# A change to a kernel

A Trainium2 kernel in raw Bass. Each change is traced through the code before it is run; then its result is given, and at the end why.

## The inputs

From the reference program:

~~~python
kernel_name = 'mk_conv_preact_d4_conv_nchw128_r4_c3ca42'
~~~

The reference program's inputs, by name, type and shape:

~~~text
x: float32 [4, 32, 16, 16]
L0_conv_w1: float32 [8, 32]
L0_conv_b1: float32 [8]
L0_conv_bn_gamma: float32 [8]
L0_conv_bn_beta: float32 [8]
L0_conv_bn_mean: float32 [8]
L0_conv_bn_var: float32 [8]
L0_conv_w2: float32 [49, 8]
L0_conv_b2: float32 [49]
L1_conv_conv1_w: float32 [32, 32, 3, 3]
L1_conv_conv1_b: float32 [32]
L1_conv_bn1_g: float32 [32]
L1_conv_bn1_b: float32 [32]
L1_conv_bn1_m: float32 [32]
L1_conv_bn1_v: float32 [32]
L1_conv_off_w: float32 [18, 32, 3, 3]
L1_conv_off_b: float32 [18]
L1_conv_dconv_w: float32 [32, 32, 3, 3]
L1_conv_dconv_b: float32 [32]
L1_conv_bn2_g: float32 [32]
L1_conv_bn2_b: float32 [32]
L1_conv_bn2_m: float32 [32]
L1_conv_bn2_v: float32 [32]
L2_conv_w_d: float32 [5, 32, 32, 1, 9]
L2_conv_w_u: float32 [5, 32, 32, 1, 9]
L2_conv_w_r: float32 [5, 32, 32, 9, 1]
L2_conv_w_l: float32 [5, 32, 32, 9, 1]
L3_conv_gn_weight: float32 [32]
L3_conv_gn_bias: float32 [32]
L3_conv_w1: float32 [64, 32]
L3_conv_b1: float32 [64]
L3_conv_w2: float32 [32, 64]
L3_conv_b2: float32 [32]
~~~

## The kernel

This version passes the check below. Parts that the changes do not touch are left out, as marked.

~~~python
from contextlib import ExitStack
import concourse.bass as bass
from concourse import mybir
F32 = mybir.dt.float32
BF16 = mybir.dt.bfloat16
ALU = mybir.AluOpType
ACT = mybir.ActivationFunctionType
AX = mybir.AxisListType
B, C, H, W = 4, 32, 16, 16
P = B * C
HW = H * W
Q = 32
RANK = 8
K7 = 7
FILTERS = RANK + 1
HALO7 = 8 + K7 - 1
ROWS7 = 11
UNITS7 = 5
HID_BANKS = (1, 2, 0, 1)
TAPS = 9
PAD = H + 2
OFFS = 2 * TAPS * B
NB = 3
STEPS = 20
LANE = 4 * H
DOTS = 4
ROUND = 12582912.0
KNN = 9
LINE = 128
LINES = 2
G = LINES * B
PARTS3 = 3 * KNN * B
SPAN = LINE * LINES
KB = KNN * B
TRIO = 3
VAR, GAMMA, BIAS, MEAN, BETA = (NB * i for i in range(5))
W1R = 5 * NB
GN_W, GN_B, FFN_B2, FFN_B1, EPS, OFF_B = (W1R + RANK * B + i for i in range(6))
NPAR = OFF_B + OFFS
C_AVG, C_PAIR, C_NORM, C_DOTS = 0, P, 2 * P, 2 * P + B
C_BASE = C_DOTS + DOTS * DOTS * B
C_IOTA = C_BASE + 2 * OFFS
NCST = C_IOTA + 16
CB_EYE, CB_NEG, CB_COUNT, CB_TAP, CB_ONE = 0, LINE, 2 * LINE, 2 * LINE + KNN * B, 2 * LINE + KNN * (B + G)
NCB = CB_ONE + LINE
W_OFF, W_DEF = 0, TAPS * OFFS
NW1 = W_DEF + TAPS * P
WARM = (9, 17, 9, 13, 1, 4)
SHIFT_BANK = 3
COLUMN_BANK = 2
HAT_GROUPS = ((0, 1), (1, 2), (2, 4), (4, 7), (7, 9))
OWN_GROUPS = 1
PAIRED_TAPS = 2
POOL_UNITS = {(6, 1)}
VECTOR_DRAINS = {27, 33, 35}
HAT_AT = {4: 2, 8: 3, 16: 4}
EARLY_STEPS = 4
BORDERS = 3
NT_ROWS = 2 * Q + B
SHIFTS = (1, PAD - 1, PAD, PAD + 1)
NEAR, FAR = 4, 4
NT_BANK, DOTS_BANK, RANK_BANK = 7, 5, 6
SPARE = TRIO * P
HALVES = (slice(0, P), slice(P, HW))
TURN_BANK = (0, 4)
IMAGE_BANK = 4
Z_BANKS = ((6, 7), (0, 1))
SUM_BANKS, SCALE_BANK = (6, 7), 2
H_BANKS, Y_BANKS = ((0, 1), (2, 3)), (4, 5)
def pieces(step):
    r = H // 2 ** (5 - step % 5)
    if step // 5 % 2:
        r = (H - r) % H
    return [(r, 0, H - r)] + ([(0, H - r, r)] if r else [])
def updates(steps):
    return sum(len(pieces(n)) for n in range(steps))
def build(nc, x_d, par_d, ident_d, taps_d, wconv_d, wa_d, wb_d, wc_d, cst_d, sel_d, sel0_d, cb_d, out_d):
    with ExitStack() as ctx:
        def sb(name, shape, dt=F32):
            return ctx.enter_context(nc.sbuf_tensor(name, shape, dt))
        def sem(name):
            return ctx.enter_context(nc.semaphore(name))
        def view(ap, *dims):
            return bass.AP(ap.tensor, ap.offset, [list(ap.ap[0])] + [list(d) for d in dims])
        ps = ctx.enter_context(nc.psum_tensor("ps", [P, 8, 512], F32))
# ... lines 86 to 149 left out
        sim = sb("sim", [P, LINES * KB + NEAR * B])
        ex = sb("ex", [P, LINES * KB])
        above = sb("above", [P, KNN - 1, LINES * KB], BF16)
        wf = sb("wf", [P, LINES, KNN, B])
        den = sb("den", [P, LINES * B])
        rden = sb("rden", [P, LINES, B])
        rdenx = sb("rdenx", [P, LINES, P])
        rb = sb("rb", [P, HW])
        prodt = sb("prodt", [P, LINES, KNN, P])
        sumt = sb("sumt", [P, LINES, TRIO, P])
        gn = sb("gn", [P, 12])
        gnout = sb("gnout", [P, HW])
        enh = sb("enh", [P, HW])
        hff = sb("hff", [P, 2, HW])
        xg = sb("xg", [P, HW])
        xe = sb("xe", [P, HW])
        y = sb("y", [P, HW])
        x_loaded, par_loaded, ident_loaded = sem("x_loaded"), sem("par_loaded"), sem("ident_loaded")
        taps_loaded, late_taps_loaded, sel0_loaded = sem("taps_loaded"), sem("late_taps_loaded"), sem("sel0_loaded")
        wa_loaded, band_zeroed, band_loaded = sem("wa_loaded"), sem("band_zeroed"), sem("band_loaded")
        cst_loaded, wc_loaded, stored = sem("cst_loaded"), sem("wc_loaded"), sem("stored")
        v_step, a_step, g_step = sem("v_step"), sem("a_step"), sem("g_step")
        bn_std, zeros_ready = sem("bn_std"), sem("zeros_ready")
        bn_ready, borders_zeroed = sem("bn_ready"), sem("borders_zeroed")
        var_ready, std_ready = sem("var_ready"), sem("std_ready")
        g0_ready, g0_turned, g0t_ready = sem("g0_ready"), sem("g0_turned"), sem("g0t_ready")
        f_done, f_ready, fparts_ready = sem("f_done"), sem("f_ready"), sem("fparts_ready")
        hid_done, hid_ready, filt_done = sem("hid_done"), sem("hid_ready"), sem("filt_done")
        prod0_ready, fold0_ready, sum0_ready = sem("prod0_ready"), sem("fold0_ready"), sem("sum0_ready")
        g1_ready, g1_laid = sem("g1_ready"), sem("g1_laid")
        conv_done, a1_ready = sem("conv_done"), sem("a1_ready")
        a1_left, a1_right, off_done = sem("a1_left"), sem("a1_right"), sem("off_done")
        base_ready = sem("base_ready")
        mixed_done, mixed_ready = sem("mixed_done"), sem("mixed_ready")
        pos_ready, own_hats_ready, dist_ready = sem("pos_ready"), sem("own_hats_ready"), sem("dist_ready")
        early_doubled = sem("early_doubled")
        absd_ready, hats_ready = sem("absd_ready"), sem("hats_ready")
        prod_v, prod_g = sem("prod_v"), sem("prod_g")
        turned, drained_a, drained_v = sem("turned"), sem("drained_a"), sem("drained_v")
        sampled, r1_ready = sem("sampled"), sem("r1_ready")
        g2_ready = sem("g2_ready")
        g1_shifted, columns_turned = sem("g1_shifted"), sem("columns_turned")
        y_laid = (sem("pair0_laid"), sem("pair1_laid"))
        z_done, band_doubled = sem("z_done"), sem("band_doubled")
        pair_updated = (sem("pair0_updated"), sem("pair1_updated"))
        rows_turned, image_turned = sem("rows_turned"), sem("image_turned")
        g3x_ready, absl_ready = sem("g3x_ready"), sem("absl_ready")
        fills_ready, lapw_ready = sem("fills_ready"), sem("lapw_ready")
        g3_ready, g3p_ready, sq_ready, map_v = sem("g3_ready"), sem("g3p_ready"), sem("sq_ready"), sem("map_v")
        g3c_ready, avg_done, avx_ready, lap_done = sem("g3c_ready"), sem("avg_done"), sem("avx_ready"), sem("lap_done")
        norms_done, norms0_ready, norms_turned = sem("norms_done"), sem("norms0_ready"), sem("norms_turned")
        dots_done, dots0_ready, dots_turned = sem("dots_done"), sem("dots0_ready"), sem("dots_turned")
        mm_ready, kn_ready = sem("mm_ready"), sem("kn_ready")
        nn_ready, rec_ready = sem("nn_ready"), sem("rec_ready")
        sim_ready, ex_ready, above_ready, rank_done = (
            sem("sim_ready"), sem("ex_ready"), sem("above_ready"), sem("rank_done"))
        gn_in, gn_paired, gn_std = sem("gn_in"), sem("gn_paired"), sem("gn_std")
        gn_ready, gnout_ready = sem("gn_ready"), sem("gnout_ready")
        wf_ready = sem("wf_ready")
        rden_ready, rdenx_ready, r_spread, rb_ready = (
            sem("rden_ready"), sem("rdenx_ready"), sem("r_spread"), sem("rb_ready"))
        p3_ready, sum_g, acc3_done = sem("p3_ready"), sem("sum_g"), sem("acc3_done")
        enh_ready, h_done, h_a, h_v = sem("enh_ready"), sem("h_done"), sem("h_a"), sem("h_v")
        ffn_done, xe_ready, y_ready = sem("ffn_done"), sem("xe_ready"), sem("y_ready")
        def group_of(k):
            return next(c for c, (k0, k1) in enumerate(HAT_GROUPS) if k0 <= k < k1)
        def hat_group(c):
            k0, k1 = HAT_GROUPS[c]
            return view(hats[:, 0, k0, 0, 0:1], (TAPS * 8 * 16, 2), (16, 8 * (k1 - k0)), (1, 16))
        def distances(c):
            k0, k1 = HAT_GROUPS[c]
            return (view(pos[:, 0, 8 * k0:8 * k0 + 1], (OFFS, 2), (1, 8 * (k1 - k0)), (0, 16)),
                    view(cst[:, C_IOTA:C_IOTA + 1], (0, 2), (0, 8 * (k1 - k0)), (1, 16)))
        def flat_group(c):
            k0, k1 = HAT_GROUPS[c]
            return view(hats[:, 0, k0, 0, 0:1], (TAPS * 8 * 16, 2), (1, 128 * (k1 - k0)))
        def turn_of(e):
            k, n = e // 4, e % 4
            return (k, n % 2, n // 2) if k < PAIRED_TAPS else (k, n // 2, n % 2)
        def turn_bank(e):
            return 1 + (e + 4) % 6
        def inner(padded):
            return padded[:, 1:1 + H, 1:1 + W]
        def rows(flat):
            return flat.rearrange("p (h w) -> p h w", w=W)
        g3v = g3p[:, :].rearrange("p (h w) -> p h w", w=PAD)
        block = ctx.enter_context(nc.Block())
        @block.sync
        def _(sp):
            sp.dma_start(x0[:, :], x_d).then_inc(x_loaded, 16)
            sp.dma_start(par[:, :], par_d).then_inc(par_loaded, 16)
            sp.dma_start(ident[:, :], ident_d).then_inc(ident_loaded, 16)
            sp.dma_start(taps7[:, 0:4, :, :], taps_d[:, 0:4, :, :]).then_inc(taps_loaded, 16)
            sp.dma_start(sel0[:, :], sel0_d).then_inc(sel0_loaded, 16)
            sp.dma_start(taps7[:, 4:FILTERS, :, :], taps_d[:, 4:FILTERS, :, :]).then_inc(late_taps_loaded, 16)
            sp.dma_start(cst[:, :], cst_d).then_inc(cst_loaded, 16)
            sp.dma_start(wconv[:, :], wconv_d).then_inc(wa_loaded, 16)
            sp.dma_start(wa[:, 0:W_DEF], wa_d[:, 0:W_DEF]).then_inc(wa_loaded, 16)
            sp.dma_start(wa[:, W_DEF:NW1], wa_d[:, W_DEF:NW1]).then_inc(wa_loaded, 16)
            for a in range(4):
                sp.dma_start(wband[Q * a:Q * a + Q, :, a:a + TAPS, :], wb_d).then_inc(band_loaded, 16)
            sp.dma_start(wc[:, :], wc_d).then_inc(wc_loaded, 16)
            sp.dma_start(cb[:, :], cb_d).then_inc(wc_loaded, 16)
            for n, pixels in enumerate(HALVES):
                sp.wait_ge(y_ready, n + 1)
                sp.dma_start(out_d[:, pixels], y[:, pixels]).then_inc(stored, 16)
            sp.wait_ge(stored, 32)
        @block.gpsimd
        def _(g):
            own = [0]
            def step(ins):
                own[0] += 1
                ins.then_inc(g_step, 1)
                g.wait_ge(g_step, own[0])
            g.memset(a1x[:, :, :], 0.0).then_inc(borders_zeroed, 1)
            g.wait_ge(prod0_ready, 1)
            step(g.tensor_tensor(part0[:, 1, :], part0[:, 0, :], prod0[:, 0, 0, :], ALU.add))
            g.wait_ge(prod0_ready, 2)
            step(g.tensor_tensor(part0[:, 2, :], part0[:, 1, :], prod0[:, 1, 0, :], ALU.add))
            step(g.tensor_tensor(part0[:, 3, :], part0[:, 2, :], prod0[:, 1, 1, :], ALU.add))
            g.wait_ge(fold0_ready, 1)
            g.tensor_tensor(part0[:, 5, :], part0[:, 3, :], part0[:, 4, :], ALU.add).then_inc(sum0_ready, 1)
            g.wait_ge(g1_ready, 1)
            g.wait_ge(cst_loaded, 16)
            g.wait_ge(par_loaded, 16)
            step(g.tensor_tensor(base[:, :, :], cst[:, C_BASE:C_BASE + 2 * OFFS].rearrange("p (a b) -> p a b", a=2),
                                 view(par[:, OFF_B:OFF_B + 1], (0, 2), (1, OFFS)), ALU.add))
            g.tensor_tensor(base0[:, :, :, :], view(base[:, 0, 0:1], (OFFS, 2), (1, 2 * B), (0, 16)),
                            view(cst[:, C_IOTA:C_IOTA + 1], (0, 2), (0, 2 * B), (1, 16)),
                            ALU.subtract).then_inc(base_ready, 1)
            g.wait_ge(base_ready, 1)
            for a in (1, 2):
                part = slice(Q * a, Q * a + Q)
                g.memset(wband[part, :, 0:a, :], 0.0).then_inc(band_zeroed, 1)
                g.memset(wband[part, :, a + TAPS:12, :], 0.0).then_inc(band_zeroed, 1)
            g.wait_ge(band_zeroed, 6)
            def multiply(k, half):
                g.wait_ge(hats_ready, group_of(k) - OWN_GROUPS + 1)
                g.wait_ge(turned, 4 * (k - 1))
                g.tensor_tensor(
                    st[:, k % 2, half, :, :].rearrange("p b (y x) -> p b y x", x=W),
                    view(hats[:, half, k, 0, 0:1], (16, B), (1, H), (0, W)),
                    view(hats[:, half, k, B, 0:1], (16, B), (0, H), (1, W)), ALU.mult).then_inc(prod_g, 1)
            for k, half in sorted(POOL_UNITS):
                multiply(k, half)
            g.wait_ge(band_loaded, 64)
            g.wait_ge(prod_g, len(POOL_UNITS))
            for n in range(EARLY_STEPS):
                g.tensor_scalar(wband[:, n, :, :], wband[:, n, :, :], 2.0, None, ALU.mult).then_inc(early_doubled, 1)
            g.wait_ge(early_doubled, EARLY_STEPS)
            g.memset(sim[:, LINES * KB:], 0.0).then_inc(fills_ready, 1)
            step(g.memset(norm32[:, :], 0.0))
            g.tensor_copy(norm32[:, 0:B], cst[:, C_NORM:C_NORM + B]).then_inc(fills_ready, 1)
            step(g.memset(lapw[:, :], 0.0))
            g.wait_ge(ident_loaded, 16)
            g.wait_ge(fills_ready, 2)
            step(g.tensor_scalar(neg[:, :], ident[0:B, 0:B], -1.0, None, ALU.mult))
            step(g.tensor_scalar(lapw[:, W:W + LINE], ident[:, :], 4.0 / C, None, ALU.mult))
            step(g.tensor_scalar(lapn[:, :], ident[:, :], -1.0 / C, None, ALU.mult))
            for to in (0, 2 * W):
                band = lapw[:, to:to + LINE]
                step(g.tensor_tensor(band, band, lapn[:, :], ALU.add))
            for n, (to, frm) in enumerate(((W + 1, 0), (W, 1))):
                band = view(lapw[:, to:to + 1], (W, 8), (1, W - 1))
                g.tensor_tensor(band, band, view(lapn[:, frm:frm + 1], (W, 8), (1, W - 1)),
                                ALU.add).then_inc(lapw_ready, 1)
                g.wait_ge(lapw_ready, n + 1)
            g.wait_ge(g3_ready, 1)
            g.tensor_copy(view(g3x[:, 1, 0:1], (17 * W, 2), (1, W)),
                          view(g3v[:, 2, 1:2], (13 * PAD, 2), (1, W))).then_inc(g3x_ready, 1)
            g.wait_ge(g3p_ready, 3)
            for dx in (0, 2):
                g.tensor_copy(rows(g3x[:, dx, :]), g3v[:, :, dx:dx + W]).then_inc(g3x_ready, 1)
            g.wait_ge(mm_ready, 4)
            step(g.tensor_scalar(df[:, 2, :], df[:, 0, :], mm[:, 1:2], mm[:, 3:4], ALU.add, ALU.mult))
            step(g.tensor_scalar(df[:, 2, :], df[:, 2, :], 7.0, ROUND, ALU.mult, ALU.add))
            g.tensor_scalar(kn[:, :], df[:, 2, :], -(ROUND - 1.0), float(KNN), ALU.add, ALU.min).then_inc(kn_ready, 1)
            g.wait_ge(gn_ready, 1)
            g.wait_ge(kn_ready, 1)
            g.tensor_scalar(rows(gnout[:, :]), g3v[:, 1:1 + H, 1:1 + W], gn[:, 3:4], par[:, GN_B:GN_B + 1],
                            ALU.mult, ALU.add).then_inc(gnout_ready, 1)
            g.wait_ge(gnout_ready, 1)
            g.tensor_tensor(xg[:, :], x3[:, :], gnout[:, :], ALU.add).then_inc(g_step, 1)
            own[0] += 1
            for half in range(2):
                g.wait_ge(p3_ready, 2 * half + 1)
                g.tensor_tensor(sumt[:, half, :, :], prodt[:, half, 0:TRIO, :], prodt[:, half, TRIO:2 * TRIO, :],
                                ALU.add).then_inc(sum_g, 1)
            g.wait_ge(g_step, own[0])
            for n, pixels in enumerate(HALVES):
                g.wait_ge(enh_ready, n + 1)
                g.tensor_tensor(xe[:, pixels], enh[:, pixels], xg[:, pixels], ALU.add).then_inc(xe_ready, 1)
        @block.scalar
        def _(a):
            def norm_std(n):
                a.wait_ge(var_ready, n + 1)
                a.activation(std[:, n:n + 1], mv[:, n, 1:2], ACT.Sqrt,
                             bias=par[:, EPS:EPS + 1]).then_inc(std_ready, 1)
            a.wait_ge(zeros_ready, 1)
            a.activation(std[:, 4:5], zeros[:, 0:1], ACT.Sqrt).then_inc(a_step, 1)
            a.wait_ge(par_loaded, 16)
            norm_std(0)
            a.activation(bnstd[:, :], par[:, VAR:VAR + NB], ACT.Sqrt,
                         bias=par[:, EPS:EPS + 1]).then_inc(bn_std, 1)
            def zero_edge(edge):
                a.activation(edge.rearrange("p n t c -> p n (t c)"), view(zeros[0:Q, 0:1], (0, STEPS), (1, 3 * C)),
                             ACT.Copy).then_inc(band_zeroed, 1)
            zero_edge(wband[0:Q, :, TAPS:12, :])
            a.wait_ge(bn_ready, 1)
            a.wait_ge(f_done, 1)
            a.activation(f0[:, :], ps[0:Q, 0, 0:HW], ACT.Relu, bias=bnshift[0:Q, 0:1],
                         scale=bnscale[0:Q, 0:1]).then_inc(f_ready, 1)
            a.activation(fparts[0:Q, :], ps[0:Q, 0, 0:HW], ACT.Relu, bias=bnshift[0:Q, 0:1],
                         scale=bnscale[0:Q, 0:1]).then_inc(f_ready, 1)
            for i in range(4):
                a.wait_ge(hid_done, i + 1)
                a.activation(hid[:, 2 * i:2 * i + 2, :].rearrange("p r n -> p (r n)"), ps[:, HID_BANKS[i], :],
                             ACT.Copy).then_inc(hid_ready, 1)
            zero_edge(wband[3 * Q:P, :, 0:3, :])
            norm_std(1)
            a.wait_ge(borders_zeroed, BORDERS)
            a.wait_ge(g1_shifted, 2)
            a.activation(g1x[:, 2:4, W:W + HW], ps[0:3 * C, SHIFT_BANK + 2:SHIFT_BANK + 4, 0:HW],
                         ACT.Copy).then_inc(g1_laid, 1)
            a.wait_ge(conv_done, 1)
            a.activation(a1x[:, 1, W:W + HW], ps[:, 0, 0:HW], ACT.Relu, bias=bnshift[:, 1:2],
                         scale=bnscale[:, 1:2]).then_inc(a1_ready, 1)
            a.wait_ge(a1_ready, 1)
            a.activation(rows(a1x[:, 2, W:W + HW])[:, :, 0:W - 1], rows(a1x[:, 1, W:W + HW])[:, :, 1:W],
                         ACT.Copy).then_inc(a1_left, 1)
            def hat(c):
                a.wait_ge(dist_ready, c + 1)
                a.activation(flat_group(c), flat_group(c), ACT.Abs).then_inc(absd_ready, 1)
                a.wait_ge(absd_ready, c - OWN_GROUPS + 1)
                a.activation(flat_group(c), flat_group(c), ACT.Relu, scale=-1.0, bias=1.0).then_inc(hats_ready, 1)
            for b in range(B):
                if b == 3:
                    hat(1)
                a.wait_ge(mixed_done, b + 1)
                a.activation(view(mixed[:, 0, TAPS * C * b:TAPS * C * b + 1], (TAPS * P, 2), (1, 8 * C)),
                             ps[:, 1 + b, :].rearrange("p (a b) -> p a b", a=2), ACT.Copy).then_inc(mixed_ready, 1)
            for e in range(4 * TAPS):
                if e == 2:
                    a.wait_ge(mixed_done, B + 1)
                    a.activation(view(mixed[:, 0, 8 * C:8 * C + 1], (TAPS * P, 2), (TAPS * C, B), (1, C)),
                                 ps[:, 0, 0:2 * P].rearrange("p (a b c) -> p a b c", a=2, b=B),
                                 ACT.Copy).then_inc(mixed_ready, 1)
                if e in HAT_AT:
                    hat(HAT_AT[e])
                if e in VECTOR_DRAINS:
                    continue
                k, kb, pair = turn_of(e)
                a.wait_ge(turned, e + 1)
                if k >= 2:
                    a.wait_ge(sampled, 2 * (k - 2) + kb + 1)
                a.activation(s[:, k % 2, kb, 2 * pair:2 * pair + 2, :], ps[:, turn_bank(e), :],
                             ACT.Copy).then_inc(drained_a, 1)
            a.wait_ge(sampled, 2 * TAPS)
            a.activation(r1[:, :], ps[:, 0, 0:HW], ACT.Relu, bias=bnshift[:, 2:3],
                         scale=bnscale[:, 2:3]).then_inc(r1_ready, 1)
            norm_std(2)
            a.wait_ge(band_zeroed, 6)
            a.wait_ge(band_loaded, 64)
            for n in range(EARLY_STEPS, STEPS):
                a.mul(wband[:, n, :, :], wband[:, n, :, :], 2.0).then_inc(band_doubled, 1)
            norm_std(3)
            a.wait_ge(g3_ready, 1)
            a.activation(rows(g3x[:, 1, W:W + HW]), g3v[:, 1:1 + H, 1:1 + W], ACT.Copy).then_inc(g3c_ready, 1)
            a.wait_ge(g3p_ready, 3)
            a.activation(maps[:, 0, :], g3p[:, :], ACT.Square).then_inc(sq_ready, 1)
            a.wait_ge(avg_done, 1)
            a.activation(avx[:, :], ps[:, 6, 0:LINES * B], ACT.Copy).then_inc(avx_ready, 1)
            a.wait_ge(norms_done, 1)
            a.activation(norms0[:, :], ps[0:3 * Q, NT_BANK, 0:PAD * W], ACT.Copy).then_inc(norms0_ready, 1)
            a.wait_ge(lap_done, 1)
            a.activation(df[:, 0, :], ps[0:B, RANK_BANK, HW:2 * HW], ACT.Abs).then_inc(absl_ready, 1)
            a.wait_ge(absl_ready, 1)
            a.activation(df[:, 1, :], df[:, 0, :], ACT.Copy, scale=-1.0).then_inc(absl_ready, 1)
            a.wait_ge(norms_turned, 1)
            a.activation(nn[:, :, :, :].rearrange("p l (y x) b -> p (l y) x b", x=3),
                         view(ps[:, NT_BANK, 0:1], (NT_ROWS, 3 * LINES), (Q, 3), (1, B)), ACT.Sqrt).then_inc(nn_ready, 1)
            a.wait_ge(dots_done, 1)
            a.activation(dots0[:, :, :].rearrange("p s n -> p (s n)"), ps[:, DOTS_BANK, :], ACT.Copy).then_inc(dots0_ready, 1)
            a.wait_ge(gn_paired, 1)
            a.activation(gn[:, 1:2], ps[:, 4, SPARE:SPARE + 1], ACT.Sqrt, bias=par[:, EPS:EPS + 1]).then_inc(gn_std, 1)
            a.wait_ge(sim_ready, 3)
            a.activation(ex[:, :], sim[:, 0:LINES * KB], ACT.Exp).then_inc(ex_ready, 1)
            a.wait_ge(rden_ready, 1)
            a.activation(rdenx[:, :, :].rearrange("p l (b c) -> p (l b) c", c=C),
                         view(rden[:, 0, 0:1], (1, LINES * B), (0, C)), ACT.Copy).then_inc(rdenx_ready, 1)
            a.wait_ge(r_spread, 1)
            a.activation(rb[:, :], ps[:, SCALE_BANK, 0:HW], ACT.Copy).then_inc(rb_ready, 1)
            for n, pixels in enumerate(HALVES):
                a.wait_ge(h_done, n + 1)
                a.activation(hff[:, 0, pixels], ps[:, H_BANKS[n][0], 0:P], ACT.Relu,
                             bias=par[:, FFN_B1:FFN_B1 + 1]).then_inc(h_a, 1)
        @block.vector
        def _(v):
            own = [0]
            def step(ins):
                own[0] += 1
                ins.then_inc(v_step, 1)
                v.wait_ge(v_step, own[0])
            def stats(n, image):
                step(v.bn_stats(st6[:, n, :], image))
                v.bn_aggr(mv[:, n, :], st6[:, n, :]).then_inc(var_ready, 1)
            def rstd_of(n):
                v.wait_ge(std_ready, n + 1)
                step(v.reciprocal(rstd[:, n:n + 1], std[:, n:n + 1]))
            def normed(n, out, image, signal):
                v.wait_ge(var_ready, n + 1)
                rstd_of(n)
                v.tensor_scalar(out, image, mv[:, n, 0:1], rstd[:, n:n + 1], ALU.subtract,
                                ALU.mult).then_inc(signal, 1)
            v.memset(zeros[:, :], 0.0).then_inc(zeros_ready, 1)
            v.memset(g1x[:, :, :], 0.0).then_inc(borders_zeroed, 1)
            v.memset(g1p[:, :, :], 0.0).then_inc(borders_zeroed, 1)
            v.wait_ge(x_loaded, 16)
            stats(0, x0[:, :])
            normed(0, g0[:, :], x0[:, :], g0_ready)
            v.wait_ge(par_loaded, 16)
            v.wait_ge(bn_std, 1)
            step(v.reciprocal(bnrec[:, :], bnstd[:, :]))
            step(v.tensor_tensor(bnscale[:, :], bnrec[:, :], par[:, GAMMA:GAMMA + NB], ALU.mult))
            step(v.tensor_tensor(bnt[:, :], par[:, BIAS:BIAS + NB], par[:, MEAN:MEAN + NB], ALU.subtract))
            step(v.tensor_tensor(bnrec[:, :], bnt[:, :], bnscale[:, :], ALU.mult))
            v.tensor_tensor(bnshift[:, :], bnrec[:, :], par[:, BETA:BETA + NB], ALU.add).then_inc(bn_ready, 1)
            v.wait_ge(g0_turned, 1)
            v.tensor_copy(g0t[:, :, :], ps[:, 2, 0:2 * P].rearrange("p (a b) -> p a b", a=2)).then_inc(g0t_ready, 1)
            v.wait_ge(f_ready, 2)
            step(v.tensor_tensor(fr0[:, 0, :], f0[:, :], fparts[0:Q, :], ALU.subtract))
            step(v.tensor_copy(fparts[Q:2 * Q, :], fr0[:, 0, :]))
            step(v.tensor_copy(fr0[:, 1, :], fparts[Q:2 * Q, :]))
            v.tensor_tensor(fparts[2 * Q:3 * Q, :], fr0[:, 0, :], fr0[:, 1, :],
                            ALU.subtract).then_inc(fparts_ready, 1)
            v.wait_ge(filt_done, 1)
            step(v.tensor_tensor(part0[:, 0, :], ps[:, 3, 0:HW], x0[:, :], ALU.add))
            v.wait_ge(hid_ready, 1)
            v.tensor_tensor(prod0[:, 0, 0, :], ps[:, 3, HW:2 * HW], hid[:, 0, :], ALU.mult).then_inc(prod0_ready, 1)
            for i in range(1, UNITS7):
                n = 2 if i < UNITS7 - 1 else 1
                v.wait_ge(filt_done, i + 1)
                v.wait_ge(hid_ready, min(i + 1, 4))
                v.tensor_tensor(prod0[:, i, 0:n, :], ps[:, 3 + i, 0:n * HW].rearrange("p (a b) -> p a b", a=n),
                                hid[:, 2 * i - 1:2 * i - 1 + n, :], ALU.mult).then_inc(prod0_ready, 1)
                if i == 2:
                    v.wait_ge(prod0_ready, 3)
                    v.tensor_tensor(part0[:, 4, :], prod0[:, 2, 0, :], prod0[:, 2, 1, :],
                                    ALU.add).then_inc(fold0_ready, 1)
            v.wait_ge(prod0_ready, UNITS7 - 1)
            step(v.tensor_tensor(part0[:, 6, :], prod0[:, 3, 0, :], prod0[:, 3, 1, :], ALU.add))
            v.wait_ge(prod0_ready, UNITS7)
            step(v.tensor_tensor(part0[:, 7, :], part0[:, 6, :], prod0[:, 4, 0, :], ALU.add))
            v.wait_ge(sum0_ready, 1)
            step(v.tensor_tensor(x1[:, :], part0[:, 7, :], part0[:, 5, :], ALU.add))
            stats(1, x1[:, :])
            v.wait_ge(borders_zeroed, BORDERS)
            normed(1, g1p[:, :, 1:1 + W], rows(x1[:, :]), g1_ready)
            v.wait_ge(g1_shifted, 1)
            v.tensor_copy(g1x[:, 0:2, W:W + HW], ps[0:3 * C, SHIFT_BANK:SHIFT_BANK + 2, 0:HW]).then_inc(g1_laid, 1)
            v.wait_ge(a1_ready, 1)
            v.tensor_copy(rows(a1x[:, 0, W:W + HW])[:, :, 1:W],
                          rows(a1x[:, 1, W:W + HW])[:, :, 0:W - 1]).then_inc(a1_right, 1)
            v.wait_ge(off_done, 1)
            v.wait_ge(base_ready, 1)
            v.tensor_tensor(hat_group(0), view(ps[:, 7, 0:1], (OFFS, 2), (1, 2 * B), (0, 16)),
                            base0[:, :, :, :], ALU.add).then_inc(dist_ready, 1)
            v.tensor_tensor(pos[:, :, :], ps[:, 7, 0:2 * OFFS].rearrange("p (a b) -> p a b", a=2),
                            base[:, :, :], ALU.add).then_inc(pos_ready, 1)
            def distance(c):
                dist, grid = distances(c)
                v.wait_ge(pos_ready, 1)
                v.tensor_tensor(hat_group(c), dist, grid, ALU.subtract).then_inc(dist_ready, 1)
            def own_hats(c):
                bits = flat_group(c).bitcast(mybir.dt.uint32)
                v.wait_ge(dist_ready, c + 1)
                step(v.tensor_scalar(bits, bits, 0x7FFFFFFF, None, ALU.bitwise_and))
                v.tensor_scalar(flat_group(c), flat_group(c), 1.0, 1.0, ALU.min,
                                ALU.subtract).then_inc(own_hats_ready, 1)
            def drain(e):
                k, kb, pair = turn_of(e)
                v.wait_ge(turned, e + 1)
                if k >= 2:
                    v.wait_ge(sampled, 2 * (k - 2) + kb + 1)
                v.tensor_copy(s[:, k % 2, kb, 2 * pair:2 * pair + 2, :],
                              ps[:, turn_bank(e), :].rearrange("p (a b) -> p a b", a=2)).then_inc(drained_v, 1)
            def multiply(k, half, low, count):
                c = group_of(k)
                v.wait_ge(*((own_hats_ready, c + 1) if c < OWN_GROUPS else (hats_ready, c - OWN_GROUPS + 1)))
                if k >= 2:
                    v.wait_ge(turned, 4 * (k - 1))
                v.tensor_tensor(
                    st[:, k % 2, half, low:low + count, :].rearrange("p b (y x) -> p b y x", x=W),
                    view(hats[:, half, k, low, 0:1], (16, count), (1, H), (0, W)),
                    view(hats[:, half, k, B + low, 0:1], (16, count), (0, H), (1, W)), ALU.mult).then_inc(prod_v, 1)
            own_hats(0)
            for k in range(PAIRED_TAPS):
                for pair in range(2):
                    for half in range(2):
                        multiply(k, half, 2 * pair, 2)
                    if k == 0:
                        distance(pair + 1)
            for k in range(PAIRED_TAPS, TAPS):
                if k == 2:
                    distance(3)
                if k == 4:
                    distance(4)
                for half in range(2):
                    if (k, half) not in POOL_UNITS:
                        multiply(k, half, 0, B)
                for e in sorted(VECTOR_DRAINS):
                    if e // 4 == k - 1:
                        drain(e)
            for e in sorted(VECTOR_DRAINS):
                if e // 4 == TAPS - 1:
                    drain(e)
            v.wait_ge(r1_ready, 1)
            step(v.tensor_tensor(x2[:, :], x1[:, :], r1[:, :], ALU.add))
            stats(2, x2[:, :])
            normed(2, g2[:, :], x2[:, :], g2_ready)
            for pair in range(2):
                v.wait_ge(columns_turned, pair + 1)
                v.tensor_copy(yt[:, 2 * pair:2 * pair + 2, :],
                              ps[:, COLUMN_BANK + 2 * pair:COLUMN_BANK + 2 * pair + 2, 0:LANE]).then_inc(y_laid[pair], 1)
            for n in range(STEPS):
                tens = yt if n < STEPS // 2 else ytb
                for pair in range(2):
                    v.wait_ge(z_done, 2 * n + pair + 1)
                    for frm, to, count in pieces(n):
                        lanes = view(tens[:, 2 * pair, to:to + 1], (H, 8), (1, count))
                        v.scalar_tensor_tensor(out=lanes, in0=view(ps[:, Z_BANKS[n >= STEPS // 2][pair], frm:frm + 1], (H, 8), (1, count)),
                                               scalar=0.0, in1=lanes, op0=ALU.max,
                                               op1=ALU.add).then_inc(pair_updated[pair], 1)
                if n == STEPS // 2 - 1:
                    for pair in range(2):
                        v.wait_ge(rows_turned, pair + 1)
                        v.tensor_copy(view(ytb[:, 2 * pair, 0:1], (4, Q), (1, 4)),
                                      view(ps[:, TURN_BANK[pair], 0:1], (1, Q), (512, 4))
                                      ).then_inc(y_laid[pair], 1)
            v.wait_ge(image_turned, 2)
            step(v.tensor_tensor(x3[:, :].rearrange("p (g i w) -> p g i w", i=4, w=W),
                                 view(ps[:, IMAGE_BANK, 0:1], (W, 4), (512, 4), (1, W)),
                                 x2[:, :].rearrange("p (g i w) -> p g i w", i=4, w=W), ALU.add))
            stats(3, x3[:, :])
            normed(3, g3v[:, 1:1 + H, 1:1 + W], rows(x3[:, :]), g3_ready)
            v.wait_ge(g3_ready, 1)
            v.tensor_copy(view(g3v[:, 0, 1:2], (17 * PAD, 2), (1, W)),
                          view(g3v[:, 2, 1:2], (13 * PAD, 2), (1, W))).then_inc(g3p_ready, 1)
            v.tensor_copy(view(g3v[:, 1, 0:1], (PAD, H), (17, 2)),
                          view(g3v[:, 1, 2:3], (PAD, H), (13, 2))).then_inc(g3p_ready, 1)
            v.tensor_copy(view(g3v[:, 0, 0:1], (17 * PAD, 2), (17, 2)),
                          view(g3v[:, 2, 2:3], (13 * PAD, 2), (13, 2))).then_inc(g3p_ready, 1)
            v.wait_ge(g3p_ready, 3)
            for m, off in enumerate(SHIFTS):
                v.tensor_tensor(maps[:, 1 + m, 0:324 - off], g3p[:, 0:324 - off], g3p[:, off:324],
                                ALU.mult).then_inc(map_v, 1)
            v.tensor_scalar(gn[:, 0:1], mv[:, 3, 1:2], rstd[:, 3:4], rstd[:, 3:4], ALU.mult,
                            ALU.mult).then_inc(gn_in, 1)
            for sign in range(2):
                v.wait_ge(absl_ready, sign + 1)
                v.tensor_reduce(mm[:, sign:sign + 1], df[:, sign, :], AX.X, ALU.max).then_inc(mm_ready, 1)
            v.wait_ge(mm_ready, 2)
            v.tensor_scalar(mm[:, 2:3], mm[:, 0:1], mm[:, 1:2], 1e-8, ALU.add, ALU.add).then_inc(mm_ready, 1)
            v.wait_ge(mm_ready, 3)
            v.reciprocal(mm[:, 3:4], mm[:, 2:3]).then_inc(mm_ready, 1)
            v.wait_ge(nn_ready, 1)
            step(v.tensor_scalar(nc_[:, :, :, :], nn[:, :, :, :], 1e-12, None, ALU.max))
            step(v.tensor_tensor(pr[:, :, :, :], nc_[:, :, :, :], view(nc_[:, 0, 4, 0:1], (KB, LINES), (0, KNN), (1, B)),
                                 ALU.mult))
            v.reciprocal(rec[:, :], pr[:, :, :, :].rearrange("p l k b -> p (l k b)")).then_inc(rec_ready, 1)
            v.wait_ge(rec_ready, 1)
            def some_k(tensor, k, count):
                return view(tensor[:, B * k:B * k + 1], (KB, LINES), (B, count), (1, B))
            v.tensor_tensor(some_k(sim, 4, 1), view(ps[:, NT_BANK, NT_ROWS + Q:NT_ROWS + Q + 1], (3 * NT_ROWS, LINES), (B, 1), (1, B)),
                            some_k(rec, 4, 1), ALU.mult).then_inc(sim_ready, 1)
            v.wait_ge(dots_turned, 1)
            v.tensor_tensor(some_k(sim, 5, DOTS), view(ps[:, 0, SPARE:SPARE + 1], (B, LINES), (512, DOTS), (1, B)),
                            some_k(rec, 5, DOTS), ALU.mult).then_inc(sim_ready, 1)
            v.tensor_tensor(some_k(sim, 0, DOTS), view(ps[:, 3, SPARE + 2 * B:SPARE + 2 * B + 1], (B, LINES), (-512, DOTS), (1, B)),
                            some_k(rec, 0, DOTS), ALU.mult).then_inc(sim_ready, 1)
            v.wait_ge(sim_ready, 3)
            v.wait_ge(fills_ready, 2)
            v.tensor_tensor(above[:, 0:NEAR, :], view(sim[:, B:B + 1], (B, NEAR), (1, LINES * KB)),
                            view(sim[:, 0:1], (0, NEAR), (1, LINES * KB)), ALU.is_gt).then_inc(above_ready, 1)
            v.tensor_tensor(view(above[:, NEAR, 0:1], (LINES * KB, FAR), (KB, LINES), (1, FAR * B)),
                            view(sim[:, B * (NEAR + 1):B * (NEAR + 1) + 1], (B, FAR), (KB, LINES), (1, FAR * B)),
                            view(sim[:, 0:1], (0, FAR), (KB, LINES), (1, FAR * B)), ALU.is_gt).then_inc(above_ready, 1)
            v.wait_ge(gn_std, 1)
            step(v.reciprocal(gn[:, 2:3], gn[:, 1:2]))
            v.tensor_tensor(gn[:, 3:4], gn[:, 2:3], par[:, GN_W:GN_W + 1], ALU.mult).then_inc(gn_ready, 1)
            v.wait_ge(ex_ready, 1)
            v.wait_ge(rank_done, 1)
            v.scalar_tensor_tensor(out=wf[:, :, :, :].rearrange("p l k b -> p (l k b)"), in0=ps[:, RANK_BANK, 0:LINES * KB],
                                   scalar=0.0, in1=ex[:, :], op0=ALU.is_lt, op1=ALU.mult).then_inc(wf_ready, 1)
            v.wait_ge(wf_ready, 1)
            def weigh(half, trio, count):
                v.tensor_tensor(view(prodt[:, half, TRIO * trio, 0:1], (TRIO * P, count), (C, TRIO * B), (1, C)),
                                view(ps[:, 3 * half + trio, 0:1], (512, count), (C, TRIO * B), (1, C)),
                                view(wf[:, half, TRIO * trio, 0:1], (TRIO * B, count), (1, TRIO * B), (0, C)),
                                ALU.mult).then_inc(p3_ready, 1)
            weigh(0, 0, 2)
            step(v.tensor_reduce(den[:, :], view(wf[:, 0, 0, 0:1], (KB, LINES), (1, B), (B, KNN)), AX.X, ALU.add))
            v.reciprocal(rden[:, :, :], den[:, :].rearrange("p (l b) -> p l b", b=B)).then_inc(rden_ready, 1)
            weigh(0, 2, 1)
            weigh(1, 0, 2)
            weigh(1, 2, 1)
            def scaled(n):
                v.wait_ge(acc3_done, n + 1)
                v.tensor_tensor(enh[:, HALVES[n]], ps[:, SUM_BANKS[n], 0:P], rb[:, HALVES[n]],
                                ALU.mult).then_inc(enh_ready, 1)
            def hidden_out(n):
                v.wait_ge(h_done, n + 1)
                v.tensor_scalar(hff[:, 1, HALVES[n]], ps[:, H_BANKS[n][1], 0:P], par[:, FFN_B1:FFN_B1 + 1], 0.0,
                                ALU.add, ALU.max).then_inc(h_v, 1)
            def result(n):
                v.wait_ge(xe_ready, n + 1)
                v.wait_ge(ffn_done, n + 1)
                v.scalar_tensor_tensor(out=y[:, HALVES[n]], in0=ps[:, Y_BANKS[n], 0:P], scalar=par[:, FFN_B2:FFN_B2 + 1],
                                       in1=xe[:, HALVES[n]], op0=ALU.add, op1=ALU.add).then_inc(y_ready, 1)
            v.wait_ge(rb_ready, 1)
            scaled(0)
            hidden_out(0)
            scaled(1)
            result(0)
            hidden_out(1)
            result(1)
        @block.tensor
        def _(t):
            def keep_warm(count, bank):
                for _ in range(count):
                    t.matmul(ps[:, bank, :], zeros[:, 0:P], zeros[:, :], start=True, stop=True)
            t.wait_ge(zeros_ready, 1)
            keep_warm(WARM[0], 7)
            t.wait_ge(ident_loaded, 16)
            t.wait_ge(par_loaded, 16)
            t.wait_ge(g0_ready, 1)
            for i in range(2):
                last = t.transpose(ps[:, 2, P * i:P * i + P], g0[:, P * i:P * i + P], ident[:, :])
            last.then_inc(g0_turned, 1)
            t.matmul(ps[0:Q, 0, 0:HW], par[:, W1R:W1R + RANK * B], g0[:, :], start=True,
                     stop=True).then_inc(f_done, 1)
            def filters(i):
                n = 2 if i < UNITS7 - 1 else 1
                out = ps[:, 3 + i, 0:n * HW].rearrange("p (r y x) -> p r y x", r=n, x=W)
                for half in range(2):
                    lo = 3 if half == 0 else 0
                    y0 = 0 if half == 0 else H - ROWS7
                    last = t.matmul(out[:, :, y0:y0 + ROWS7, :], g0t[:, half, :],
                                    taps7[:, 2 * i:2 * i + n, lo:lo + ROWS7, :],
                                    start=(half == 0), stop=(half == 1), skip_group_check=True)
                last.then_inc(filt_done, 1)
            def spread(i):
                if i == 3:
                    t.wait_ge(hid_ready, 1)
                for j in range(2):
                    r = 2 * i + j
                    last = t.matmul(ps[:, HID_BANKS[i], HW * j:HW * j + HW], sel0[:, P * r:P * r + P], fparts[:, :],
                                    start=True, stop=True)
                last.then_inc(hid_done, 1)
# ... lines 709 to 766 left out
            def drained(e):
                v_count = sum(d <= e for d in VECTOR_DRAINS)
                if e in VECTOR_DRAINS:
                    t.wait_ge(drained_v, v_count)
                else:
                    t.wait_ge(drained_a, e + 1 - v_count)
            def products_of(k, pair):
                if k < PAIRED_TAPS:
                    t.wait_ge(prod_v, 4 * k + 2 * pair + 2)
                    return
                done = [(i, h) for i in range(PAIRED_TAPS, k + 1) for h in range(2)]
                pool = sum(u in POOL_UNITS for u in done)
                t.wait_ge(prod_v, 4 * PAIRED_TAPS + len(done) - pool)
                if (k, 0) in POOL_UNITS or (k, 1) in POOL_UNITS:
                    t.wait_ge(prod_g, pool)
            def turn_hats(e):
                k, kb, pair = turn_of(e)
                products_of(k, pair)
                if 2 <= e < 6:
                    t.wait_ge(mixed_ready, e - 1)
                if e >= 6:
                    drained(e - 6)
                for i in range(2):
                    for half in range(2):
                        last = t.transpose(ps[:, turn_bank(e), HW * i + P * half:HW * i + P * half + P],
                                           st[:, k % 2, half, 2 * pair + i, P * kb:P * kb + P], ident[:, :])
                last.then_inc(turned, 1)
            def sample(k):
                for kb in range(2):
                    for e in range(4 * k, 4 * k + 4):
                        if turn_of(e)[1] == kb:
                            drained(e)
                    for b in range(B):
                        col = TAPS * C * b + C * k
                        last = t.matmul(ps[Q * b:Q * b + Q, 0, 0:HW], mixed[:, kb, col:col + C],
                                        s[:, k % 2, kb, b, :], start=(k == 0 and kb == 0),
                                        stop=(k == TAPS - 1 and kb == 1))
                    last.then_inc(sampled, 1)
# ... lines 805 to 815 left out
            def turn_rows(pair):
                t.wait_ge(pair_updated[pair], updates(STEPS // 2))
                for n in range(16):
                    j, i = n % 4, (n + n // 4) % 4
                    last = t.matmul(ps[Q * i:Q * i + Q, TURN_BANK[pair] + j, 0:Q],
                                    ident[Q * j:Q * j + Q, Q * j:Q * j + Q],
                                    view(yt[Q * j:Q * j + Q, 2 * pair, i:i + 1], (LANE, 2), (4, 4), (H, 4)),
                                    start=True, stop=True)
                last.then_inc(rows_turned, 1)
            def turn_image(pair):
                t.wait_ge(pair_updated[pair], updates(STEPS))
                for n in range(8):
                    i, b = n % 4, 2 * pair + (n + n // 4) % 2
                    last = t.matmul(ps[Q * b:Q * b + Q, IMAGE_BANK + i, 0:LANE],
                                    ident[Q * i:Q * i + Q, Q * i:Q * i + Q], ytb[Q * i:Q * i + Q, b, :],
                                    start=True, stop=True)
                last.then_inc(image_turned, 1)
# ... lines 833 to 870 left out
            def turn_patch(half, dy, dx):
                return t.transpose(ps[:, 3 * half + dy, P * dx:P * dx + P],
                                   g3x[:, dx, P * half + W * dy:P * half + W * dy + P], ident[:, :])
# ... lines 874 to 938 left out
            def rank(o):
                n = (KNN - o) * B
                for k, sign in ((0, CB_EYE), (o, CB_NEG)):
                    last = t.matmul(view(ps[:, RANK_BANK, B * k:B * k + 1], (KB, LINES), (1, n)), cb[:, sign:sign + LINE],
                                    view(above[:, o - 1, 0:1], (KB, LINES), (1, n)),
                                    start=False, stop=False, skip_group_check=True)
                return last
# ... lines 946 to 958 left out
            def hidden(n, image, first):
                for b in range(B):
                    i, j = b // 2, b % 2
                    last = t.matmul(ps[64 * j:64 * j + 64, H_BANKS[n][i], 0:P],
                                    wc[C * b:C * b + C, P * i + 64 * j:P * i + 64 * j + 64], image[C * b:C * b + C, HALVES[n]],
                                    start=first, stop=not first, skip_group_check=True)
                return last
            def add_turned(half, term, first=False, last=False):
                return t.matmul(ps[:, SUM_BANKS[half], 0:P], term, ident[:, :], start=first, stop=last)
            def add_own(half):
                for k in range(2 * TRIO, KNN):
                    add_turned(half, prodt[:, half, k, :], first=(k == 2 * TRIO))
            def add_sums(half):
                t.wait_ge(sum_g, half + 1)
                for k in range(TRIO):
                    last = add_turned(half, sumt[:, half, k, :], last=(k == TRIO - 1))
                last.then_inc(acc3_done, 1)
            def outputs(n):
                t.wait_ge(h_a, n + 1)
                t.wait_ge(h_v, n + 1)
                for b in range(B):
                    i, j = b // 2, b % 2
                    last = t.matmul(ps[C * b:C * b + C, Y_BANKS[n], 0:P],
                                    wc[64 * j:64 * j + 64, P * (2 + i) + C * b:P * (2 + i) + C * b + C],
                                    hff[64 * j:64 * j + 64, i, HALVES[n]], start=True, stop=True)
                last.then_inc(ffn_done, 1)
# ... lines 985 to 1005 left out
def kernel(**inputs):
# ... lines 1007 to 1012 left out
    def per_channel(a):
        return np.tile(a, B)[:, None]
    def per_map(a):
        return np.concatenate([np.repeat(a, B), np.ones(P - RANK * B, f32)])[:, None]
# ... lines 1017 to 1026 left out
    ] + [w1.reshape(P, RANK * B), per_channel(f['L3_conv_gn_weight']),
         per_channel(f['L3_conv_gn_bias']), per_channel(f['L3_conv_b2']),
         np.tile(f['L3_conv_b1'], 2)[:, None],
         np.full((P, 1), 1e-5, f32), np.tile(off_b, (P, 1))], 1)
# ... lines 1031 to 1084 left out
    args = [nc.dram_tensor(k, a.shape, F32 if a.dtype == f32 else BF16, kind="ExternalInput").ap()
            for k, a in arrays.items()]
    out = nc.dram_tensor("out", (P, HW), F32, kind="ExternalOutput").ap()
# ... lines 1088 to 1091 left out
~~~

## The check

Each version is built for the chip and then run in the instruction-level simulator with its race detector on. The run must end, and the outputs must be finite and agree with the reference within bounds. A version can fail by a data race, a semaphore race, a deadlock, NaN or inf, wrong values, a read of memory that it has not written, or a refusal by the build. The simulator fills memory that was never written with NaN and refuses most reads of bytes that still belong to an earlier tile. The race detector takes semaphore waits and drains, with what follows from them, as order. Queue order serves between TensorE's matmuls and transposes, except in the row-tile case below; on another engine it does not order a compute instruction's write after an earlier compute instruction's read, whatever the distance. It also counts as data races, when nothing orders them, two engines on one PSUM bank and 32-partition quadrant, reads included; two matmuls from different row tiles of one tiling mode into one bank and quadrant; and two Pool instructions in which different Q7 cores both read or both write the same 16 partitions, the cores being counted from each operand's start partition. A wait on an engine's compute instruction covers its earlier compute instructions. Most reads of SBUF or PSUM bytes last written under another tensor's name are refused, padding included.

## Change 1, to the kernel above

~~~diff
--- before.py
+++ after.py
@@ -283,6 +283,10 @@
                 g.memset(wband[part, :, 0:a, :], 0.0).then_inc(band_zeroed, 1)
                 g.memset(wband[part, :, a + TAPS:12, :], 0.0).then_inc(band_zeroed, 1)
             g.wait_ge(band_zeroed, 6)
+            g.wait_ge(pos_ready, 1)
+            for c in range(1, len(HAT_GROUPS)):
+                dist, grid = distances(c)
+                g.tensor_tensor(hat_group(c), dist, grid, ALU.subtract).then_inc(dist_ready, 1)
             def multiply(k, half):
                 g.wait_ge(hats_ready, group_of(k) - OWN_GROUPS + 1)
                 g.wait_ge(turned, 4 * (k - 1))
@@ -516,10 +520,6 @@
                             base0[:, :, :, :], ALU.add).then_inc(dist_ready, 1)
             v.tensor_tensor(pos[:, :, :], ps[:, 7, 0:2 * OFFS].rearrange("p (a b) -> p a b", a=2),
                             base[:, :, :], ALU.add).then_inc(pos_ready, 1)
-            def distance(c):
-                dist, grid = distances(c)
-                v.wait_ge(pos_ready, 1)
-                v.tensor_tensor(hat_group(c), dist, grid, ALU.subtract).then_inc(dist_ready, 1)
             def own_hats(c):
                 bits = flat_group(c).bitcast(mybir.dt.uint32)
                 v.wait_ge(dist_ready, c + 1)
@@ -547,13 +547,7 @@
                 for pair in range(2):
                     for half in range(2):
                         multiply(k, half, 2 * pair, 2)
-                    if k == 0:
-                        distance(pair + 1)
             for k in range(PAIRED_TAPS, TAPS):
-                if k == 2:
-                    distance(3)
-                if k == 4:
-                    distance(4)
                 for half in range(2):
                     if (k, half) not in POOL_UNITS:
                         multiply(k, half, 0, B)
~~~

### Trace

1. The hunks, in order:
 - Pool: after `g.wait_ge(band_zeroed, 6)` a wait on `pos_ready` >= 1, then for c = 1..4 a subtract reading `pos` and `cst`, writing `hat_group(c)` in `hats`, and incrementing `dist_ready`.
 - Vector: the helper `distance(c)` goes, with its wait on `pos_ready` and its increment of `dist_ready`.
 - Vector: the calls `distance(pair + 1)` (c = 1, 2), `distance(3)` and `distance(4)` go.

2. Counts on `dist_ready`. Vector's group-0 add gives 1. Pool then gives 2, 3, 4, 5 for c = 1, 2, 3, 4. ScalarE waits `a.wait_ge(dist_ready, c + 1)`: c=1 needs 2, c=2 needs 3, c=4 needs 5. The total is 5 as before, and each value names the same group.

3. Can a Pool increment stand in for Vector's, meeting `v.wait_ge(dist_ready, c + 1)` in `own_hats(0)` with group 0 unwritten? Vector issues the group-0 add with `.then_inc(dist_ready, 1)` and then the `pos` add with `.then_inc(pos_ready, 1)`. Pool waits for `pos_ready` >= 1, and a wait on an engine's compute instruction covers its earlier compute instructions. So Vector's increment to 1 precedes all four of Pool's. The value may already be 5 when Vector tests for 1, which is harmless: nothing clears it. The threshold 1 is always met by Vector, and 2..5 always by Pool's ordered stream.

4. New reads on Pool. `pos` is written only by Vector's add, covered by the new wait. `cst` arrives by DMA, and Pool executed `g.wait_ge(cst_loaded, 16)` before `base`. Nothing printed rewrites `pos` or that part of `cst`.

5. Do the writes overlap another engine's work on `hats`? Each half holds 9*128 = 1152 elements. Group 0 is elements 0..127; group 1 is 128..255; group 2 is 256..511; group 3 is 512..895; group 4 is 896..1151. Vector's `own_hats(0)` and its tap-0 multiplies stay in 0..127. ScalarE's Abs on group c follows its `dist_ready` wait, and its Relu follows `absd_ready`. Vector's multiply for k=1 waits `hats_ready` >= 1, for k=2 >= 2, for k=8 >= 4. Pool's unit (6,1) waits `hats_ready` >= 3. Every multiply that reads a Pool-written group is behind ScalarE's Relu, itself behind Pool's subtract.

6. Operand legality. The output is (1152,2),(16,8n),(1,16) and the inputs are (OFFS,2),(1,8n),(0,16) and (0,2),(0,8n),(1,16): three free dimensions each, the form Pool already runs for `base0`. For n=3 they span 2*24*16 = 768 elements on both sides. All three operands are SBUF tensors, so the Trainium skill's rule in "GPSIMD Engine Reference" that Pool has no PSUM access is kept. The allocations of `hats` and `pos` are left out, but both are already used by Vector in this very expression.

7. Pool neighbours. The preceding `wband` memsets start at partitions 32 and 64, so their core numbering differs from an instruction starting at 0. They increment `band_zeroed`, and the wait for 6 (four of Pool, two of ScalarE) completes them all. The four subtracts start at partition 0 and cover the same rows per core; none reads another's output. The following multiply also starts at 0, so no differing core split meets unfenced.

8. Could the earlier Pool wait close a cycle? `pos_ready` needs `off_done` and `base_ready`; the latter is issued by Pool before the wait. Previously the next Pool instruction was (6,1), waiting `hats_ready` >= 3, which itself required distances behind `pos_ready`. So all later Pool work, such as `early_doubled`, already lay behind `pos_ready`. ScalarE's hat(1) at b == 3 now needs only Pool's first subtract, which waits on no ScalarE hat or drain. Vector at k=1 waits for that hat, a chain Pool -> ScalarE -> Vector with no edge back.

9. What else did the removed lines order? The `pos_ready` wait protected only `distance`'s own read. ScalarE's wait on `dist_ready` 2..5 also used to cover Vector's earlier multiplies, for example the pair-0 products of tap 0. ScalarE never touches `st`; its writes to `s` are guarded by `turned` and `sampled`, and its group-c writes touch bytes Vector has not yet read. TensorE's later reuse of bank 7 follows Vector products through `prod_v` waits, which cover the two bank-7 reads. Lines 709 to 766, the offset convolution and mixing on TensorE, are left out; no printed wait there depends on who increments `dist_ready`.

10. Values. The subtract keeps operand order `dist` minus `grid` and the same tensors; no integer or narrowed path appears, and `prod_v`/`prod_g` counts are unchanged because distances never incremented them.

11. No fault was found. The riskiest new access is Pool's write of groups 1 to 4 with increments shared on `dist_ready`; `g.wait_ge(pos_ready, 1)` after Vector's in-order pair closes it. The forecast is that the run ends cleanly with matching values, the residual doubt lying in the unprinted TensorE lines and in how a two-engine semaphore is judged.

Verdict before the run: it passes the check (chance of passing: 91 in 100).

### Result

The version passed the check. It also gave the right result on a Trainium2 chip.

## Why change 1 passed

A near version failed with a data race:

~~~text
RaceCondition: Serialization hazard (Pool instruction with Q7 core 0 writing SBUF partitions 32-47 then Pool instruction with Q7 core 2 writing SBUF partitions 32-47): the earlier instruction is Pool instruction #14 and engine Pool is only synchronized with Pool instructions through #12 when the current instruction issues; two Q7 cores both reading, or both writing, the same 16 SBUF partitions at the same time can corrupt data and hang the Pool engine (seen on trn2 hardware). Make the Pool engine wait for the earlier instruction's completion before it issues the current one.
Earlier instruction:
[cut]
~~~

From that version to this one:

~~~diff
--- before.py
+++ after.py
@@ -283,9 +283,9 @@
                 g.memset(wband[part, :, 0:a, :], 0.0).then_inc(band_zeroed, 1)
                 g.memset(wband[part, :, a + TAPS:12, :], 0.0).then_inc(band_zeroed, 1)
+            g.wait_ge(band_zeroed, 6)
             g.wait_ge(pos_ready, 1)
             for c in range(1, len(HAT_GROUPS)):
                 dist, grid = distances(c)
                 g.tensor_tensor(hat_group(c), dist, grid, ALU.subtract).then_inc(dist_ready, 1)
-            g.wait_ge(band_zeroed, 6)
             def multiply(k, half):
                 g.wait_ge(hats_ready, group_of(k) - OWN_GROUPS + 1)
~~~

The new Pool subtracts follow Pool memsets with a different core split. `g.memset(wband[part, :, 0:a, :], 0.0)` and its partner start at partition 32 (a=1) or 64 (a=2). The Q7 cores are counted from the operand's start, so core 0 writes partitions 32-47 in the a=1 memsets. `hat_group(c)` starts at partition 0, so core 2 writes 32-47 there. The check's rule, repeated in the message, is that two Pool instructions whose different cores both write the same 16 partitions need a wait on completion. Different buffers do not remove the hazard.

The line that holds is `g.wait_ge(band_zeroed, 6)` ahead of the subtracts: four Pool memsets plus two ScalarE edges make 6, so the wait needs every memset finished. The near version issued the subtracts before that line. Its only new wait was `pos_ready`, which rests on `base_ready`, raised by Pool before the memsets; it says nothing about them. The message shows that gap: core 0 then core 2 on 32-47, Pool synchronized only through #12 while the earlier instruction is #14. That #14 is an a=1 memset and the later one the first subtract is likely, not named.

Data order holds too: `pos_ready` covers Vector's group-0 add and `pos`, and ScalarE takes groups by `dist_ready` 2 to 5.

The trace in hindsight. The forecast was right. Step 7 decided it: it set the memsets starting at 32 and 64 against subtracts starting at 0 and closed the pair with the wait for 6. Steps 3 and 5 closed the shared semaphore and the hat groups. Step 11 named the `pos_ready` wait as the closing line of the riskiest access; the near version had that same line and still failed, so the `band_zeroed` wait was the more delicate guard. Step 9's remark on lines 709 to 766 rested on left-out code. The pass settles, for the simulator, the doubt about two engines incrementing `dist_ready` and about the unprinted TensorE lines; the separate chip run gave the right result.

To carry over. When work moves onto Pool, compare each new instruction's start partition with those of the Pool instructions before it, even on other buffers. Where the core splits differ on shared partitions, check that a wait on the completion of the earlier ones or of a later Pool compute instruction, or an explicit drain, stands between; a wait on another engine covers them only if that engine's signal follows their completion.
